# A change to a kernel

A Trainium2 kernel in raw Bass. Each change is traced through the code before it is run; then its result is given, and at the end why.

## The inputs

From the reference program:

~~~python
kernel_name = 'mk_xattn_ffn_d2_seqx_r4_a936d3'
~~~

The reference program's inputs, by name, type and shape:

~~~text
x: float32 [8, 256, 512]
ctx_2048: float32 [8, 256, 512]
mask_Bx1x2048_fk1: float32 [8, 1, 512]
mask_BxSx4224_bf0: bool [8, 256, 1056]
L0_xattn_Wq: float32 [256, 256]
L0_xattn_bq: float32 [256]
L0_xattn_Wk: float32 [256, 256]
L0_xattn_bk: float32 [256]
L0_xattn_Wv: float32 [256, 256]
L0_xattn_bv: float32 [256]
L0_ffn_weight1: bfloat16 [1408, 512]
L0_ffn_weight2: bfloat16 [1408, 512]
L0_ffn_weight3: bfloat16 [512, 1408]
L1_xattn_wq: float32 [512, 512]
L1_xattn_wk: float32 [512, 512]
L1_xattn_wv: float32 [512, 512]
L1_xattn_wo: float32 [512, 512]
L1_ffn_w1: float32 [1408, 512]
L1_ffn_w2: float32 [1408, 512]
L1_ffn_w3: float32 [512, 1408]
~~~

## The kernel

This version passes the check below. Parts that the changes do not touch are left out, as marked.

~~~python
from contextlib import ExitStack
import concourse.bass as bass
from concourse import mybir
F32 = mybir.dt.float32
BF16 = mybir.dt.bfloat16
FP16 = mybir.dt.float16
ALU = mybir.AluOpType
ACT = mybir.ActivationFunctionType
AX = mybir.AxisListType
P = 128
B = 8
S = 256
D = 512
F = 1408
DK = D // P
SK = S // P
# ... lines 17 to 41 left out
def wait(eng, sem, value):
    if isinstance(value, int) and value <= 0:
        return
    eng.wait_ge(sem, value)
# ... lines 46 to 52 left out
    def __init__(self, eng, sem, base=0):
        self.eng, self.sem, self.base, self.n = eng, sem, base, 0
# ... lines 55 to 58 left out
def make_tools(nc, ctx):
    def sb(name, shape, dt):
        return ctx.enter_context(nc.sbuf_tensor(name, shape, dt))
    def ps(name, shape, dt=F32):
        return ctx.enter_context(nc.psum_tensor(name, shape, dt))
    def sem(name):
        return ctx.enter_context(nc.semaphore(name))
    return sb, ps, sem
def weights_block(nc, keep, dram, A):
    early = ExitStack()
    sb, ps, sem = make_tools(nc, early)
# ... lines 70 to 75 left out
    keep["x_in"] = [sem(f"x_in2_{h}") for h in range(2)]
    keep["out_store"] = sem("out_store")
    scope = ExitStack()
    sb, ps, sem = make_tools(nc, scope)
    WIDE = BPP * QB
# ... lines 81 to 110 left out
    wq = keep["x_early"][:].bitcast(BF16)[:, 0:WIDE]
# ... lines 112 to 123 left out
    w_in = [sem(f"w_in{w}") for w in range(3)]
# ... lines 125 to 188 left out
    def sync(sp):
# ... lines 190 to 211 left out
        load(0, 3, FK, w_in[0])
        yield "first weight"
        load(1, 0, FK, w_in[1])
        peaks_round(0)
        load(2, 0, DK, w_in[2])
# ... lines 217 to 232 left out
    def scalar(act):
# ... lines 234 to 241 left out
        for u in range(UNITS):
            w, q = u // 4, u % 4
            act.wait_ge(clipped, u + 1)
            for j in range(NA):
# ... lines 246 to 248 left out
                nc.scalar.activation(sa[:, n % RING_A, :], wn[w][:, UNIT * q:UNIT * (q + 1)], ACT.Sign,
                                     bias=edge[:, j:j + 1]).then_inc(a_made, 1)
# ... lines 251 to 258 left out
    def tensor(pe):
        pe.wait_ge(const_b, 3)
        done = 0
        def side_job(n):
# ... lines 263 to 274 left out
            for e in range(m):
                last = nc.tensor.transpose(pt[:, P * e:P * (e + 1)], wq[:, c0 + P * e:c0 + P * (e + 1)],
# ... lines 277 to 304 left out
    def vector(dve):
        step = Chain(dve, chain)
# ... lines 307 to 311 left out
        def peaks(n):
            w, lo, hi = PEAKS[n]
            dve.wait_ge(w_in[w] if n else w_first, 16)
# ... lines 315 to 318 left out
        def prepare(u):
            w, q = u // 4, u % 4
            part = wn[w][:, UNIT * q:UNIT * (q + 1)]
            by = rpeak[:, w, UB * q:UB * (q + 1)].unsqueeze(2).broadcast_to([P, UB, QB])
# ... lines 323 to 338 left out
        def scalers(r):
# ... lines 340 to 344 left out
            mean_b = mean[:, v0:v1].unsqueeze(2).broadcast_to([SP_P, n, P])
            step(nc.vector.tensor_tensor(cen[:, v0:v1, :], pk[:, v0:v1, :], mean_b, ALU.subtract))
# ... lines 347 to 353 left out
            step(nc.vector.tensor_tensor(dq6, cen6, qf[:, two].unsqueeze(2).broadcast_to([SP_P, 2 * n, QB]), ALU.mult))
            step(nc.vector.tensor_scalar(qs[:, v0:v1, :], dq[:, v0:v1, :], ROUND, ROUND, ALU.add, ALU.subtract))
# ... lines 356 to 358 left out
            step(nc.vector.tensor_tensor(dq6, qs6, rq[:, two].unsqueeze(2).broadcast_to([SP_P, 2 * n, QB]), ALU.mult))
            nc.vector.tensor_tensor(rp[:, v0:v1, :], dq[:, v0:v1, :], mean_b, ALU.add).then_inc(rep_done, 1)
        def dequantise(u):
# ... lines 362 to 368 left out
            out = wq[:, UNIT * q:UNIT * (q + 1)]
            nc.vector.scalar_tensor_tensor(out[:, 0:512].rearrange("p (n e) -> p n e", e=QB),
                                           a[:, 0, :].rearrange("p (n e) -> p n e", e=QB), OFFSET,
                                           by[:, 0:8].unsqueeze(2).broadcast_to([P, 8, QB]), ALU.add, ALU.mult)
            nc.vector.scalar_tensor_tensor(out[:, 512:1408].rearrange("p (a n e) -> p a n e", a=2, e=QB),
                                           a[:, 1:3, 0:448].rearrange("p a (n e) -> p a n e", e=QB), OFFSET,
                                           by[:, 8:22].rearrange("p (a n) -> p a n", a=2).unsqueeze(3)
                                           .broadcast_to([P, 2, 7, QB]), ALU.add, ALU.mult).then_inc(unit_dve, 1)
# ... lines 377 to 404 left out
def attention_scales_of(keep):
    t = keep["att_scales"]
    return t[:, 0:6], t[:, 6:12], t[:, 12:14], t[:, 14:15], t[:, 15:16]
def early_tiles(keep):
    x = keep["x_early"][:, 0:2 * SK * D].rearrange("p (h k d) -> p h k d", h=2, d=D)
    xn = keep["x_early"][:, 2 * SK * D:3 * SK * D].rearrange("p (k d) -> p k d", d=D)
    return x, xn
def head_attention_block(nc, keep, dram, A):
    W = keep["weights"]
    with ExitStack() as ctx:
        ctx.enter_context(W["scope"])
        sb, ps, sem = make_tools(nc, ctx)
        wq = sb("wq", [P, SK, S], F32)
        wk = sb("wk", [P, SK, S], F32)
        wv = sb("wv", [P, SK, S], F32)
        bq = sb("bq", [P, SK], F32)
        bq4 = sb("bq4", [P, SK], F32)
        bk = sb("bk", [P, SK], F32)
        bv = sb("bv", [P, S], F32)
        halfpow = sb("halfpow", [P, SK], F32)
        pjunk = sb("pjunk", [P, 64], F32)
# ... lines 426 to 432 stand in the diff
        mv = sb("mv", [P, SK, 2], F32)
        rstd = sb("rstd", [P, SK], F32)
        mrow = sb("mrow", [P, D], F32)
        mall = sb("mall", [B, D], F32)
        mcol = sb("mcol", [P, DK, B], F32)
        msrc = sb("msrc", [P, DK], F32)
        splits = sb("splits", [P, 6 * D], F32)
        qf = [splits[:, D * i:D * (i + 1)] for i in range(2)]
        qp = [splits[:, D * (2 + i):D * (3 + i)].bitcast(FP16).rearrange("p (r t) -> p r t", r=2) for i in range(2)]
        qb = [splits[:, D * (2 + i):D * (3 + i)].bitcast(BF16).rearrange("p (r t) -> p r t", r=2) for i in range(2)]
        stacks = sb("stacks", [P, 2, NG * D], F32)
        Qs, Ks = (stacks[:, i].bitcast(FP16).rearrange("p (g s t) -> p g s t", g=NG, s=2) for i in range(2))
        Qb, Kb = (stacks[:, i].bitcast(BF16).rearrange("p (g s t) -> p g s t", g=NG, s=2) for i in range(2))
        mrows = sb("mask_rows", [B, 8, D], FP16)
        bks = sb("bks", [P, SK], F32)
        htops = sb("head_tops", [P, 8], F32)
        htop5 = sb("head_top5", [5, 8], F32)
        hbound = sb("head_bound", [P, 8], F32)
        hscale = sb("head_scale", [P, 8], F32)
        prob = W["prob"]
        vst = sb("vst", [P, DK, S], F32)
# ... lines 454 to 460 left out
        x2, xn2 = early_tiles(keep)
        xh, xl = keep["x_parts"][:, 0], keep["x_parts"][:, 1]
        hid_scale, ctx_top = keep["hid_scale"], keep["ctx_top"]
        rep_rows = tgt[0:SP_P, 0, 0:P].bitcast(BF16).rearrange("p (w j) -> p w j", w=2)
        one_row = tgt[0:1, 0, P:2 * P]
        ones5 = tgt[0:5, 0, 2 * P:3 * P]
        rep_top = tgt[0:SP_P, 1, 0:2]
        rep_two = tgt[0:1, 1, 2:4]
        hid_one = tgt[0:1, 1, 4:5]
        tops = tgt[:, 1, 8:13]
        top5 = tgt[0:5, 1, 16:17]
        diag5 = tgt[0:5, 1, 24:29]
        bound = tgt[:, 1, 32:37]
        inv = tgt[:, 1, 40:46]
        scale, unscale, kv_scale, s_scale, o_scale = attention_scales_of(keep)
        raw = [inputs[:].rearrange("p a k d -> p (a k d)"), splits[:, 0:4 * D]]
        turned2 = W["level"][0][:, 0:2, :]
        level = [W["level"][i][:, c, :] for i in range(2) for c in range(3)]
        pA, pB = level[0:3], level[3:6]
        pV, pM = W["pV"], W["pM"]
        mk, mr = xres[0:B, 0, :], xres[0:B, 1, :]
        flat_stacks = stacks[:].rearrange("p a n -> p (a n)")
        homes = ([flat_stacks[:, SK * D * i:SK * D * (i + 1)] for i in range(4)]
# ... lines 484 to 490 stand in the diff
        s = {n: sem(n) for n in names.split() if n != "out_store"}
        s["out_store"] = keep["out_store"]
        q_out = [sem(f"q_out{i}") for i in range(2)]
        filled = [sem(f"filled{i}") for i in range(NG)]
        maxrow = [sem(f"maxrow{i}") for i in range(NG)]
        x_t = A["x"].rearrange("b (k p) d -> b p k d", p=P)
        c_t = A["ctx"].rearrange("b (k p) d -> b p k d", p=P)
        x1_t = dram["x1"].rearrange("b (k p) d -> b p k d", p=P)
        m_row = A["mask"]
        FILL = 16 * 8
        LNCH = 3
        MISC = {
            (0, 0): [("q", 0, 1), ("k", 0, 1)], (0, 1): [("nm", 1, 0), None], (0, 2): [("t", 3, -1), None],
            (0, 3): [("o", 0, -1), ("o", 1, -1)],
            (1, 0): [("q", 1, 1), ("k", 1, 1)], (1, 1): [("nm", 2, 0), None], (1, 2): [("t", 0, 0), None],
            (2, 1): [("nm", 3, 0), None], (2, 2): [("t", 1, 0), None], (2, 3): [("v", 0, 1), ("v", 1, 1)],
            (3, 1): [("nm", 0, 1), None], (3, 2): [("t", 2, 0), None],
        }
        LAST = {(2, 1): [None, ("rep", 0, 0)], (2, 3): [None, ("one", 0, 0)], (3, 0): [("x", 0, 0), None],
                (3, 1): [("top", 0, 0), None], (3, 3): [("spread", 0, 0), None]}
        FIRST = {3: ("mask", 0, 0), 4: ("htop", 0, 0), 5: ("hspread", 0, 0), 6: ("q", 0, 0), 7: ("k", 0, 0), 8: ("q", 1, 0),
                 9: ("k", 1, 0), 10: ("v", 0, 0), 11: ("v", 1, 0)}
        def emptied(kind, i, n):
            if kind == "mask":
# ... lines 515 to 523 left out
            if kind == "t":
                return s["t_done"], 4 * n + i + 1
            if kind == "nm":
                return s["nm_act"], 4 * n + i + 1
# ... lines 528 to 535 left out
            return s["out_done"], 2 * n + i + 2
# ... lines 537 to 548 left out
            if at:
                return here[at - 1], b
            return (PROLOGUE[-1], b) if first else (steady[-1], b - 1)
        block = ctx.enter_context(nc.Block())
        def over_sequences(body):
            for b in range(B):
                body(b, b == 0, b == B - 1, b >= B - 2)
        @block.sync
        def _(sp):
            weights = W["sync"](sp)
            next(weights)
            sp.dma_start(mk, A["mask"].rearrange("b o t -> (b o) t")).then_inc(s["mask_in"], 16)
            sp.dma_start(mall[:], A["mask"].rearrange("b o t -> (b o) t")).then_inc(s["mall_in"], 16)
            next(weights)
            sp.dma_start(xin[:], x_t[0]).then_inc(s["x_in"], 16)
            for t, src in ((wq, "a0wqt"), (wk, "a0wkt"), (wv, "a0wvt")):
                sp.dma_start(t[:], A[src].rearrange("(k p) o -> p k o", p=P)).then_inc(s["w_in"], 16)
            for t, src in ((bq, "a0bq"), (bk, "a0bk")):
                sp.dma_start(t[:], A[src].rearrange("(k p) -> p k", p=P),
                             allow_slow_non_contiguous=True).then_inc(s["w_in"], 16)
            sp.dma_start(bv[:], A["a0bv"].partition_broadcast(P)).then_inc(s["w_in"], 16)
            def load_x(b):
# ... lines 571 to 578 stand in the diff
            def store_parts(b, ot):
                for n, to in enumerate((dram["q"], dram["k"])):
                    sp.wait_ge(s["q_pool"], 4 * b + 2 * ot + n + 1)
                    to = to[b, :, P * ot:P * (ot + 1), :].rearrange("r p t -> p r t")
                    high = to[:, 0:3:2, :] if n else to[:, 0:2, :]
                    sp.dma_start(high, qb[n][:, 0:1, :].broadcast_to([P, 2, D])).then_inc(q_out[n], 16)
                    sp.dma_start(to[:, 2 - n, :], qb[n][:, 1, :]).then_inc(q_out[n], 16)
            def fill(b, g):
                wait(sp, s["b_pe"], 64 * b + 16 * (g + 1) - 64)
                stored = 32 * (2 * b + g // 2 + 1)
                sp.wait_ge(q_out[0], stored)
                sp.wait_ge(q_out[1], stored)
                of = slice(4 * HD * g, 4 * HD * (g + 1))
                for h in range(2):
                    at = HALF * h
                    for to, src in ((Qb, dram["q"]), (Kb, dram["k"])):
                        parts = src[b, :, of, :].rearrange("r (d s h) t -> h r d s t", s=2, h=2)[h]
                        sp.dma_start(to[at:at + MASK_ROW, g, :, :], parts).then_inc(filled[g], 16)
                    rq, rk = dram["rowq"][b], dram["rowk"][b, 0:STACK - MASK_ROW]
                    sp.dma_start(Qb[at + MASK_ROW:at + MAX_ROW, g, :, :],
                                 rq.unsqueeze(1).broadcast_to([MASK_ROWS, 2, D])).then_inc(filled[g], 16)
                    sp.dma_start(Kb[at + MASK_ROW:at + STACK, g, :, :],
                                 rk.unsqueeze(1).broadcast_to([STACK - MASK_ROW, 2, D])).then_inc(filled[g], 16)
            def store_masks():
                rows = mrows[:].bitcast(BF16)
                for to, src, times in ((dram["rowq"][:, 0:3], rows[:, 0:1], 3), (dram["rowq"][:, 3:6], rows[:, 1:2], 3),
# ... lines 605 to 608 left out
                    if times > 1:
                        src = src.broadcast_to([B, times, D])
                    sp.dma_start(to, src).then_inc(s["mask_out"], 16)
            def load_attention_weights():
                sp.wait_ge(s["v_pe"], 2 * B)
                sp.wait_ge(q_out[0], 64 * B)
                sp.wait_ge(q_out[1], 64 * B)
                for i, n in enumerate(WAT):
                    wait(sp, s["topped"], i - 1)
# ... lines 618 to 620 left out
            load_ctx(0)
            next(weights)
            for lo, hi, home in ((0, 4, flat_stacks), (4, 7, splits[:]), (7, 8, homes[7])):
                sp.dma_start(home.rearrange("p (b k d) -> p b k d", k=SK, d=D),
                             A["ctx"][lo:hi].rearrange("b (k p) d -> p b k d", p=P)).then_inc(s["ctx_in"], 16)
            next(weights)
            load_x(1)
            sp.wait_ge(s["mask_done"], 1)
            store_masks()
            sp.wait_ge(s["mask_out"], 16 * 9)
            for ot in range(2):
                store_parts(0, ot)
                fill(0, 2 * ot)
                fill(0, 2 * ot + 1)
            load_ctx(1)
            load_mrow(1)
            def body(b, first, last, ending):
                if b == 4:
                    sp.wait_ge(s["out_store"], 16 * 3)
                    sp.wait_ge(W["turned_act"], W["turns"])
                    for h in range(2):
                        sp.dma_start(x2[:, h], x1_t[h]).then_inc(keep["x_in"][h], 16)
                if last:
# ... lines 644 to 649 stand in the diff
                    fill(b + 1, 0)
                if not first:
                    sp.wait_ge(s["out_done"], 2 * b + 1)
                    sp.dma_start(x1_t[b - 1], xres[:]).then_inc(s["out_store"], 16)
                if not last:
                    store_parts(b + 1, 1)
                    fill(b + 1, 1)
                if not last:
                    fill(b + 1, 2)
                sp.wait_ge(s["out_store"], 16 * (b + 1))
                sp.dma_start(xres[:], x_t[b]).then_inc(s["xr_in"], 16)
                if last:
# ... lines 662 to 668 stand in the diff
            sp.wait_ge(s["out_done"], 2 * B + 1)
            sp.dma_start(x1_t[B - 1], xres[:]).then_inc(s["out_store"], 16)
        @block.tensor
        def _(pe):
            held = []
            def run(kind, i, n):
                if kind == "x":
                    pe.wait_ge(s["max_done"], 64 * B)
                    pe.wait_ge(s["ln_done"], 2 * B + 2)
                    for k in range(DK):
                        for t in range(SK):
                            c = (k % 2) * S + t * P
                            x = nc.tensor.transpose(turned2[:, k // 2, c:c + P], xn2[:, t, P * k:P * (k + 1)], keep["identf"][:])
                    x.then_inc(s["x_turned"], 1)
                    return
                if held:
                    pe.wait_ge(*emptied(*held.pop()))
                held.append((kind, i, n))
                if kind == "mask":
                    pe.wait_ge(s["mall_in"], 16)
                    for tt in range(DK):
                        x = nc.tensor.transpose(pM[:, B * tt:B * (tt + 1)], mall[:, P * tt:P * (tt + 1)],
                                                keep["identf"][0:B, 0:B])
                    x.then_inc(s["mcol_pe"], 1)
                elif kind == "htop":
                    pe.wait_ge(s["htopped"], 5)
                    nc.tensor.matmul(pM[0:5, 0:P], htops[:, 0:5], keep["identf"][:], start=True,
                                     stop=True).then_inc(s["htop_pe"], 1)
                elif kind == "hspread":
                    pe.wait_ge(s["htop_diag"], 1)
                    nc.tensor.matmul(pM[:, 0:5], W["ones"][0:5, :], htop5[:, 1:6], start=True,
                                     stop=True).then_inc(s["hspread"], 1)
                elif kind in "qk":
                    if kind == "q":
# ... lines 703 to 709 stand in the diff
                    x.then_inc(s["q_pe"], 1)
                elif kind == "v":
# ... lines 712 to 718 stand in the diff
                    pe.wait_ge(s["av_act"], 4 * n + i + 1)
                    for tt in range(DK):
                        x = nc.tensor.transpose(pM[:, P * tt:P * (tt + 1)], U[:, P * tt:P * (tt + 1)],
                                                keep["identf"][:])
                    x.then_inc(s["t_pe"], 1)
                elif kind == "nm":
                    pe.wait_ge(s["nmp_done"], 4 * n + i + 1)
                    for tt in range(DK):
                        x = nc.tensor.matmul(pM[0:2 * G, P * tt:P * (tt + 1)], nmp[:, :, :, :, tt], keep["identb"][:],
                                             start=True, stop=True)
                    x.then_inc(s["nm_pe"], 1)
                elif kind == "rep":
                    pe.wait_ge(s["rep_peaked"], 1)
                    for w in range(2):
                        x = nc.tensor.matmul(pM[0:1, P * w:P * w + SP_P], rep_top[:, w:w + 1],
                                             keep["identf"][0:SP_P, 0:SP_P], start=True, stop=True)
                    x.then_inc(s["rep_turned"], 1)
                elif kind == "one":
                    pe.wait_ge(s["rep_peaked_one"], 1)
                    pe.wait_ge(s["scale_one"], 1)
                    nc.tensor.matmul(pM[:, 0:1], one_row, hid_one, start=True, stop=True).then_inc(s["scale_all"], 1)
# ... lines 740 to 746 left out
                else:
                    pe.wait_ge(s["t_done"], 4 * n + 4)
# ... lines 749 to 751 left out
                    x.then_inc(s["o_pe"], 1)
            def row_scores(b, g, u):
# ... lines 754 to 756 left out
                wait(pe, s["max_done"], n - 2)
# ... lines 758 to 761 left out
            def column_scores(b, g, c, j):
# ... lines 763 to 765 left out
                wait(pe, s["exp_done"], n - 2)
                rows = slice(HALF * (j % 2), HALF * (j % 2) + STACK)
                nc.tensor.matmul(pB[n % 3], Ks[rows, g, j // 2, P * c:P * (c + 1)], Qs[rows, g, j // 2, :],
                                 start=True, stop=True).then_inc(s["b_pe"], 1)
            def values(b, g, c):
                pe.wait_ge(s["exp_done"], 64 * b + 16 * g + 4 * c + 4)
                if c == 0:
                    wait(pe, s["av_act"], 4 * b + g)
# ... lines 774 to 777 left out
                x.then_inc(s["av_pe"], 1)
            for u in W["tensor"](pe):
                if u == 6:
                    pe.wait_ge(s["w_in"], 96)
# ... lines 782 to 819 left out
        def _(act):
            def q_evac(b, i, which=(0, 1)):
                for n in which:
                    act.wait_ge(s["q_pe"], 4 * b + 2 * i + n + 1)
                    if n == 0:
                        act.wait_ge(s["hscaled"], 1)
                    wait(act, s["q_pool"], 4 * b + 2 * i + n - 1)
                    nc.scalar.activation(qf[n][:], pM[:], ACT.Identity, bias=(bks if n else bq4)[:, i:i + 1],
                                         scale=hscale[:, 2 - n:3 - n]).then_inc(s["q_act"], 1)
            def nm_evac(b, g):
                act.wait_ge(s["nm_pe"], 4 * b + g + 1)
                if g >= 2:
                    act.wait_ge(maxrow[g - 2], 32 * (b + 1))
                else:
                    wait(act, maxrow[g + 2], 32 * b)
                nc.scalar.activation(nrow[g % 2][:], pM[0:2 * G, :], ACT.Copy).then_inc(s["nm_act"], 1)
            def exps(b, g, c, half):
                for j in (2 * half, 2 * half + 1):
                    act.wait_ge(s["b_pe"], 64 * b + 16 * g + 4 * c + j + 1)
                    if j == 0:
                        wait(act, s["av_pe"], 16 * b + 4 * (g - 1) + c + 1)
                    nc.scalar.activation(prob[:, c, j, :], pB[(64 * b + 16 * g + 4 * c + j) % 3], ACT.Exp,
                                         scale=hscale[:, 5:6]).then_inc(s["exp_done"], 1)
            def av_evac(b, g):
                act.wait_ge(s["av_pe"], 16 * b + 4 * g + 4)
                wait(act, s["t_pe"], 4 * b + g)
                nc.scalar.activation(U[:], pV[:], ACT.Copy).then_inc(s["av_act"], 1)
# ... lines 847 to 884 left out
        def _(pool):
            W["gpsimd"](pool)
            carry = Carrier(nc.gpsimd, pjunk)
            nc.gpsimd.memset(halfpow[:], -0.5)
            nc.gpsimd.memset(pjunk[:], 0.0).then_inc(s["const_ln"], 1)
            nc.gpsimd.memset(vt[:], 0.0).then_inc(s["vt_zero"], 1)
            pool.wait_ge(s["vt_zero"], 1)
            nc.gpsimd.memset(vt[:, :, :, :, HD:HD + 1], 1.0).then_inc(s["vt_zero"], 1)
            pool.wait_ge(s["vt_zero"], 2)
            pool.wait_ge(s["const_ln"], 1)
            def ln_pow(b):
                pool.wait_ge(s["ln_var"], b + 1)
                wait(pool, s["ln_done"], 2 * b)
                nc.gpsimd.tensor_tensor(rstd[:], mv[:, :, 1], halfpow[:], ALU.pow).then_inc(s["ln_rstd"], 1)
            def split(b, i, which=(0, 1)):
                for n in which:
# ... lines 901 to 904 left out
                    wait(pool, q_out[n], 32 * (2 * b + i))
                    wait(pool, s["q_pool"], e)
# ... lines 907 to 909 left out
                    nc.gpsimd.tensor_scalar(qp[n][:, 0, :], qf[n], 1.0, 0.0, ALU.mult, ALU.add).then_inc(s["plch"], 1)
                    pool.wait_ge(s["plch"], e + 1)
                    nc.gpsimd.tensor_tensor(qp[n][:, 1, :], qf[n], qp[n][:, 0, :], ALU.subtract).then_inc(s["q_pool"], 1)
            def value_group(b, g):
                if g == 0:
                    pool.wait_ge(s["mcol_set"], 1)
                    wait(pool, s["vt_ready"], 4 * b)
                    nc.gpsimd.tensor_copy(msrc[:], mcol[:, :, b]).then_inc(s["msrc_set"], 1)
                    pool.wait_ge(s["msrc_set"], b + 1)
                    pool.wait_ge(s["v_dve"], 2 * b + 2)
                wait(pool, s["av_pe"], 16 * b + 4 * (g - 1))
                carry()
                for c in range(DK):
                    x = nc.gpsimd.tensor_scalar(vt[:, g % 2, c, :, 0:HD],
                                                vst[:, c, 4 * HD * g:4 * HD * (g + 1)].rearrange("p (j d) -> p j d", d=HD),
                                                msrc[:, c:c + 1], 1.0, ALU.mult, ALU.mult)
                    x.then_inc(s["vt_ready"] if c == DK - 1 else s["vcopy"], 1)
            def max_rows(b, g):
                pool.wait_ge(s["nm_act"], 4 * b + g + 1)
                wait(pool, s["b_pe"], 64 * b + 16 * g - 48)
                for h in range(2):
                    pool.dma_start(Qb[HALF * h + MAX_ROW:HALF * h + STACK, g, :, :],
                                   nrow[g % 2][G * h:G * (h + 1), :].bitcast(BF16)).then_inc(maxrow[g], 16)
            mask_step = Chain(pool, s["mask_chain"])
            def copy(a, src):
                return nc.gpsimd.tensor_scalar(a, src, 1.0, 0.0, ALU.mult, ALU.add)
            def mask_parts(src, n):
# ... lines 937 to 954 stand in the diff
            value_group(0, 0)
            max_rows(0, 0)
            def body(b, first, last, ending):
                for g in range(NG):
                    if not last and g < 2:
                        split(b + 1, g, (0,))
                    if g < NG - 1:
                        max_rows(b, g + 1)
                    elif not last:
                        max_rows(b + 1, 0)
                    if g < NG - 1:
                        value_group(b, g + 1)
                    elif not last:
                        value_group(b + 1, 0)
                    if not last and g < 2:
                        split(b + 1, g, (1,))
                    if g == 2 and not ending:
                        ln_pow(b + 2)
                    if g >= 2 and last:
                        ln_pow(B + g - 2)
            over_sequences(body)
        @block.vector
        def _(dve):
            def ln_stats(b):
                dve.wait_ge(s["x_in"], 16 * (b + 1))
                for k in range(SK):
                    nc.vector.bn_stats(st[:, k, :], xin[:, k, :]).then_inc(s["ln_stat"], 1)
                for k in range(SK):
                    dve.wait_ge(s["ln_stat"], 4 * b + k + 1)
                    carry()
                    nc.vector.bn_aggr(mv[:, k, :], st[:, k, :]).then_inc(s["ln_stat"], 1)
                dve.wait_ge(s["ln_stat"], 4 * b + 4)
                nc.vector.tensor_scalar(mv[:, :, 1], mv[:, :, 1], LN_EPS, None, ALU.add).then_inc(s["ln_var"], 1)
            def dense_norm(h):
                b = B + h
                dve.wait_ge(keep["x_in"][h], 16)
                for k in range(SK):
                    nc.vector.bn_stats(st[:, k, :], x2[:, h, k, :]).then_inc(s["ln_stat"], 1)
                for k in range(SK):
                    dve.wait_ge(s["ln_stat"], 4 * b + k + 1)
                    carry()
                    nc.vector.bn_aggr(mv[:, k, :], st[:, k, :]).then_inc(s["ln_stat"], 1)
                dve.wait_ge(s["ln_stat"], 4 * b + 4)
                nc.vector.tensor_scalar(mv[:, :, 1], mv[:, :, 1], LN_EPS, None, ALU.add).then_inc(s["ln_var"], 1)
                dve.wait_ge(s["ln_rstd"], b + 1)
                if h:
                    dve.wait_ge(s["x_turned"], 1)
                for k in range(SK):
                    nc.vector.tensor_scalar(xn2[:, k, :], x2[:, h, k, :], mv[:, k, 0:1], rstd[:, k:k + 1],
                                            ALU.subtract, ALU.mult).then_inc(s["ln_done"], 1)
            def dense_low():
                dve.wait_ge(s["x_high"], 1)
                nc.vector.scalar_tensor_tensor(xl.rearrange("p k t -> p (k t)"), turned2.rearrange("p a b -> p (a b)"), XS,
                                               xh.rearrange("p k t -> p (k t)"), ALU.mult,
                                               ALU.subtract).then_inc(s["x_low"], 1)
# ... lines 1010 to 1021 left out
            def attention_scales():
# ... lines 1023 to 1027 left out
                step(nc.vector.scalar_tensor_tensor(inv[:, 4:6], bound[:, 0:2], float(D),
                                                    bound[:, 4:5].broadcast_to([P, 2]), ALU.mult, ALU.max))
# ... lines 1030 to 1065 left out
            def ln_apply(b):
                dve.wait_ge(s["ln_rstd"], b + 1)
                wait(dve, s["q_pe"], 4 * b - 1)
                for k in range(SK):
                    nc.vector.tensor_scalar(tgt[:, k, :], xin[:, k, :], mv[:, k, 0:1], rstd[:, k:k + 1],
                                            ALU.subtract, ALU.mult).then_inc(s["ln_done"], 1)
            def head_tops():
                dve.wait_ge(s["w_in"], 96)
                for n, t in enumerate((wq[:].rearrange("p k o -> p (k o)"), wk[:].rearrange("p k o -> p (k o)"), bq[:], bk[:])):
# ... lines 1075 to 1077 left out
                dve.wait_ge(s["ctx_summed"], B)
                nc.vector.tensor_reduce(htops[:, 4:5], ctx_top[:], AX.X, ALU.max).then_inc(s["htopped"], 1)
            def head_top():
                dve.wait_ge(s["htop_pe"], 1)
                nc.vector.tensor_reduce(htop5[:, 0:1], pM[0:5, 0:P], AX.X, ALU.max).then_inc(s["htop_read"], 1)
                dve.wait_ge(s["htop_read"], 1)
                nc.vector.tensor_scalar(htop5[:, 1:6], keep["identf"][0:5, 0:5], htop5[:, 0:1], None,
                                        ALU.mult).then_inc(s["htop_diag"], 1)
            def head_scales():
                step = Chain(dve, s["hs_chain"])
                dve.wait_ge(s["hspread"], 1)
                nc.vector.tensor_scalar(hbound[:, 0:5], pM[:, 0:5], 1.0e-15, None, ALU.max).then_inc(s["hbound_read"], 1)
                dve.wait_ge(s["hbound_read"], 1)
                step(nc.vector.scalar_tensor_tensor(hbound[:, 5:6], hbound[:, 0:1], 8192.0, hbound[:, 2:3], ALU.mult, ALU.add))
                step(nc.vector.scalar_tensor_tensor(hbound[:, 6:7], hbound[:, 4:5], 1.0 * P, hbound[:, 1:2], ALU.mult, ALU.mult))
                step(nc.vector.tensor_tensor(hbound[:, 6:7], hbound[:, 6:7], hbound[:, 3:4], ALU.add))
                step(nc.vector.reciprocal(hbound[:, 5:7], hbound[:, 5:7]))
                bits = hbound[:, 5:7].bitcast(mybir.dt.int32)
                step(nc.vector.tensor_scalar(bits, bits, 0x7F800000, None, ALU.bitwise_and))
                step(nc.vector.tensor_scalar(hscale[:, 0:2], hbound[:, 5:7], 2.0 ** 13, MASK_BY, ALU.mult, ALU.min))
                step(nc.vector.tensor_scalar(hscale[:, 2:3], hscale[:, 0:1], 0.25, None, ALU.mult))
                step(nc.vector.scalar_tensor_tensor(hscale[:, 3:4], hscale[:, 0:1], MASK_BY, hscale[:, 1:2], ALU.mult, ALU.mult))
# ... lines 1100 to 1107 stand in the diff
                    if u == 0:
                        wait(dve, s["nmp_done"], 4 * b + g - 1)
                    h, half, tt = row_unit(u)
                    nc.vector.tensor_reduce(nmx[:, g % 2, h, half, tt:tt + 1], pA[(64 * b + 16 * g + u) % 3], AX.X, ALU.max,
                                            negate=True).then_inc(s["max_done"], 1)
            def max_parts(b, g):
                e = 4 * b + g
                src = nmx[:, g % 2]
                dve.wait_ge(s["max_done"], 16 * (e + 1))
                wait(dve, s["nm_pe"], e)
                nc.vector.tensor_scalar(nmp[:, :, 0], src, 1.0 / MAX_BY, None, ALU.mult).then_inc(s["nm_a"], 1)
                dve.wait_ge(s["nm_a"], e + 1)
                nc.vector.scalar_tensor_tensor(nmp[:, :, 1], src, 1.0 / MAX_BY, nmp[:, :, 0], ALU.mult,
                                               ALU.subtract).then_inc(s["nmp_done"], 1)
            def v_evac(b, i):
                dve.wait_ge(s["v_pe"], 2 * b + i + 1)
                if i == 0:
                    wait(dve, s["vt_ready"], 4 * b)
                for k in range(2):
                    x = nc.vector.tensor_tensor(vst[:, 2 * i + k, :], pM[:, S * k:S * (k + 1)], bv[:], ALU.add)
                    x.then_inc(s["v_dve"] if k else s["dch"], 1)
            def normalise(b, g):
                e = 4 * b + g
                dve.wait_ge(s["t_pe"], e + 1)
                t4 = pM[:].rearrange("p (t j c) -> p t j c", t=DK, c=32)
                nc.vector.reciprocal(rs[:], t4[:, :, :, HD]).then_inc(s["t_a"], 1)
                dve.wait_ge(s["t_a"], 2 * e + 1)
                nc.vector.tensor_tensor(rs[:], rs[:], mcol[:, :, b].unsqueeze(2).broadcast_to([P, DK, G]),
                                        ALU.mult).then_inc(s["t_a"], 1)
                dve.wait_ge(s["t_a"], 2 * e + 2)
                if g == 0:
                    wait(dve, s["o_pe"], 2 * b)
                nc.vector.tensor_tensor(O[:, :, 4 * HD * g:4 * HD * (g + 1)].rearrange("p t (j d) -> p t j d", d=HD),
                                        t4[:, :, :, 0:HD], rs[:].unsqueeze(3).broadcast_to([P, DK, G, HD]),
                                        ALU.mult).then_inc(s["t_done"], 1)
            def residual(b, which=(0, 1)):
                for i in which:
                    if i == 0:
                        dve.wait_ge(s["xr_in"], 16 * (b + 1))
                    dve.wait_ge(s["o_pe"], 2 * b + i + 1)
                    nc.vector.tensor_tensor(xres[:, i, :], pM[:], xres[:, i, :], ALU.add).then_inc(s["out_done"], 1)
            carry = Carrier(nc.vector, vjunk)
            step0 = Chain(dve, s["dch"])
            step0(nc.vector.memset(vjunk[:], 0.0))
            nc.vector.memset(start_junk[:, 0:1], 0.0).then_inc(s["out_done"], 1)
            nc.vector.memset(start_junk[:, 1:2], 0.0).then_inc(s["out_store"], 16)
# ... lines 1154 to 1222 left out
def dense_block(nc, keep, dram, A, out):
    with ExitStack() as ctx:
        ctx.enter_context(keep["early"])
        sb, ps, sem = make_tools(nc, ctx)
        UNIT = FK * D // 4
        wat = {n: sb("w1" + n, [P, 2, DK, D], FP16) for n in ("q", "k", "v", "o")}
        halfpow = sb("halfpow2", [P, 2], F32)
# ... lines 1230 to 1260 left out
        bias = sb("bias", [P, SK], F32)
# ... lines 1262 to 1265 left out
        x_in, stored = keep["x_in"], keep["out_store"]
# ... lines 1267 to 1276 left out
        ln_var = sem("ln_var2")
        ln_rstd = sem("ln_rstd2")
        ln_done = sem("ln_done2")
# ... lines 1280 to 1318 left out
        def find(kind, l, h, i=0):
# ... lines 1320 to 1367 left out
        def _(sp):
# ... lines 1369 to 1372 left out
            def load_chunk(n, again):
# ... lines 1374 to 1379 left out
                for lo, hi, src in runs(n):
                    dst = (wf_again if again else wf)[n % 2][:, lo:hi]
                    if len(src.shape) == 3:
                        dst = dst.rearrange("p (k d) -> p k d", d=D)
                    sp.dma_start(dst, src).then_inc(wf_in[n % 2], 16)
# ... lines 1385 to 1396 left out
            def load_context(it, i):
                wait(sp, ctx_low, 4 * it + i - 1)
                src = (ct_src, c_src)[i // 2][2 * it + i % 2]
                sp.dma_start(stage[i % 2][:].rearrange("p (k n) -> p k n", n=src.shape[-1]), src).then_inc(stage_in[i % 2], 16)
            def body(it, last=False):
# ... lines 1402 to 1408 left out
                for h in range(2):
# ... lines 1410 to 1412 left out
                    if not last:
                        sp.dma_start(x[:, h], x_src[2 * it + 2 + h]).then_inc(x_in[h], 16)
# ... lines 1415 to 1419 left out
        def _(pe):
# ... lines 1421 to 1429 left out
            def turn(it, l, h, ps_, ln_no):
                pe.wait_ge(ln_done, ln_no)
# ... lines 1432 to 1436 left out
            def product(it, job, ps_):
                kind, l, h, i = job
                if kind == "up":
                    if i == 0:
                        wait(pe, dve_did, turn_count("dve", it, l, h))
# ... lines 1442 to 1467 left out
                if kind in "qk":
                    if kind == "k":
                        wait(pe, dve_did, turn_count("dve", it, 1, h))
# ... lines 1471 to 1547 left out
        def _(act):
            def part(it, n, job, count):
                kind, l, h, i = job
                src = bank[n % 4]
                act.wait_ge(made, count)
                flat = src[:].rearrange("p a b -> p (a b)")
                if kind == "turn":
                    y = nc.scalar.activation(xh.rearrange("p k t -> p (k t)"), flat, ACT.Copy, scale=XS)
                elif kind == "up":
                    m = UPS[i][1]
                    wait(act, dve_did, dve_at(it, n) - 1)
                    y = nc.scalar.activation(th[:, 0:m, :], src[:, 0:m, 0:S], ACT.Tanh, scale=0.5 / XS)
                elif kind in ("q", "k", "v", "pt", "av"):
                    y = nc.scalar.activation(halves(kind, h, 0), flat, ACT.Copy, scale=by(kind))
                else:
                    act.wait_ge(dve_did, dve_at(it, n))
                    for t in range(SK):
                        y = nc.scalar.activation(pr[h][:, t, :], src[:, t, :], ACT.Exp, bias=bias[:, t:t + 1],
# ... lines 1566 to 1602 left out
        def _(pool):
            pool.wait_ge(stored, 16 * B + 16)
            nc.gpsimd.memset(halfpow[:], -0.5).then_inc(const, 1)
            pool.wait_ge(const, 1)
            def power(n):
                pool.wait_ge(ln_var, n + 1)
                wait(pool, ln_done, 2 * n)
                nc.gpsimd.tensor_tensor(rstd[:], mv[:, :, 1], halfpow[:], ALU.pow).then_inc(ln_rstd, 1)
# ... lines 1611 to 1614 left out
        def _(dve):
            def norm(it, l, h, step):
                idx = ln_index(it, l, h)
                if l == 0:
                    dve.wait_ge(x_in[h], 16 * (it + 1))
# ... lines 1620 to 1626 left out
                nc.vector.tensor_scalar(mv[:, :, 1], mv[:, :, 1], LN_EPS, None, ALU.add).then_inc(ln_var, 1)
                dve.wait_ge(ln_rstd, idx + 1)
                order = [(0, 0), (0, 1), (1, 0), (1, 1), (2, 0), (2, 1)]
                p = order.index((l, h))
                if p:
                    wait(dve, made, turn_count("made", it, *order[p - 1]))
                else:
                    wait(dve, made, turn_count("made", it, 2, 1) - N if not isinstance(it, int) or it else 0)
                for k in range(SK):
                    nc.vector.tensor_scalar(xn[:, k, :], x[:, h, k, :], mv[:, k, 0:1], rstd[:, k:k + 1],
                                            ALU.subtract, ALU.mult).then_inc(ln_done, 1)
            def part(it, n, job, count, acount, step):
                kind, l, h, i = job
                src = bank[n % 4]
                flat = src[:].rearrange("p a b -> p (a b)")
                if kind == "turn":
                    dve.wait_ge(act_did, acount)
                    nc.vector.scalar_tensor_tensor(xl[:].rearrange("p k t -> p (k t)"), flat, XS,
                                                   xh[:].rearrange("p k t -> p (k t)"), ALU.mult,
                                                   ALU.subtract).then_inc(dve_did, 1)
                elif kind == "up":
                    f0, m = UPS[i]
                    dve.wait_ge(act_did, acount)
                    a, b_ = src[:, 0:m, 0:S], src[:, 0:m, S:2 * S]
                    if i == 0:
                        o = find("down", l, 1 - h)
                        wait(dve, made, made_at(it, o) if h else made_at(it, o) - N)
                    if l == 0:
# ... lines 1655 to 1657 left out
                        nc.vector.scalar_tensor_tensor(hid0[:, 1, f0:f0 + m, :], hv[:, 0:m], hid_scale[:, 0:1],
                                                       hid0[:, 0, f0:f0 + m, :], ALU.mult,
                                                       ALU.subtract).then_inc(dve_did, 1)
                    else:
                        step(nc.vector.scalar_tensor_tensor(ga[:, 0:m], th[:, 0:m], 1.0, b_, ALU.add, ALU.mult))
                        step(nc.vector.tensor_scalar(hid1[:, 0, f0:f0 + m, :], ga[:, 0:m], 0.5 * HS / XS, None, ALU.mult))
                        nc.vector.scalar_tensor_tensor(hid1[:, 1, f0:f0 + m, :], ga[:, 0:m], 0.5 * HS / XS,
                                                       hid1[:, 0, f0:f0 + m, :], ALU.mult,
                                                       ALU.subtract).then_inc(dve_did, 1)
# ... lines 1667 to 1672 left out
                elif kind == "s":
                    dve.wait_ge(made, count)
                    step(nc.vector.tensor_reduce(mx[:], src[:], AX.X, ALU.max, negate=True))
                    nc.vector.tensor_scalar(bias[:], mx[:], s_scale, None, ALU.mult).then_inc(dve_did, 1)
                elif kind in ("q", "k", "v", "pt", "av"):
                    dve.wait_ge(act_did, acount)
                    nc.vector.scalar_tensor_tensor(halves(kind, h, 1), flat, by(kind), halves(kind, h, 0), ALU.mult,
                                                   ALU.subtract).then_inc(dve_did, 1)
                else:
# ... lines 1682 to 1684 left out
                    for t in range(SK):
                        y = nc.vector.scalar_tensor_tensor(x[:, h, t, :], src[:, t, :], rinv[:, t:t + 1], x[:, h, t, :],
# ... lines 1687 to 1689 left out
            def weight_low(n):
                i = WAT.index(n)
                dve.wait_ge(w_high, list(SPLIT_AFTER.values()).index(n) + 1)
                nc.vector.scalar_tensor_tensor(wat[n][:, 1].rearrange("p k e -> p (k e)"), raw[n], scale[:, i:i + 1],
                                               wat[n][:, 0].rearrange("p k e -> p (k e)"), ALU.mult,
                                               ALU.subtract).then_inc(w_low, 1)
            def context_low(it, i):
                dst, c = context(i)
                dve.wait_ge(ctx_high, 4 * it + i + 1)
                nc.vector.scalar_tensor_tensor(dst[:, 1].rearrange("p a b -> p (a b)"), stage[i % 2][:], scale[:, c:c + 1],
                                               dst[:, 0].rearrange("p a b -> p (a b)"), ALU.mult,
                                               ALU.subtract).then_inc(ctx_low, 1)
# ... lines 1702 to 1710 left out
            def ternary(n, step):
# ... lines 1712 to 1715 left out
                nc.vector.scalar_tensor_tensor(out, wf_again[n % 2], thr[:, t:t + 1], out, ALU.is_gt,
                                               ALU.subtract).then_inc(tern, 1)
# ... lines 1718 to 1767 left out
        sb, ps, sem = make_tools(nc, ctx)
# ... lines 1769 to 1796 left out
def kernel(**inputs):
# ... lines 1798 to 1802 left out
    for name, of in list(_INS.items()) + list(_TURNED.items()):
        a = laid_out(name, np.asarray(inputs[of]))
        arrays[f"in_{name}"] = a
        A[name] = nc.dram_tensor(f"in_{name}", a.shape, mybir.dt.from_np(a.dtype), kind="ExternalInput").ap()
# ... lines 1807 to 1810 left out
~~~

## The check

Each version is built for the chip and then run in the instruction-level simulator with its race detector on. The run must end, and the outputs must be finite and agree with the reference within bounds. A version can fail by a data race, a semaphore race, a deadlock, NaN or inf, wrong values, a read of memory that it has not written, or a refusal by the build. The simulator fills memory that was never written with NaN and refuses most reads of bytes that still belong to an earlier tile.

## Change 1, to the kernel above

~~~diff
--- before.py
+++ after.py
@@ -426,7 +426,9 @@
         vjunk = sb("vjunk", [P, 64], F32)
         start_junk = sb("start_junk", [P, 2], F32)
         inputs = sb("inputs", [P, 2, SK, D], F32)
-        xin, cx = inputs[:, 0], inputs[:, 1]
+        xin = inputs[:, 0]
+        cx_other = sb("cx_other", [P, SK, D], F32)
+        cx = [inputs[:, 1], cx_other[:]]
         xres = sb("xres", [P, SK, D], F32)
         tgt = sb("tgt", [P, SK, D], F32)
         st = sb("st", [P, SK, 6], F32)
@@ -484,7 +486,7 @@
                  + [splits[:, SK * D * i:SK * D * (i + 1)] for i in range(3)] + [vst[:].rearrange("p k d -> p (k d)")])
         names = ("w_in const_ln x_in  cx_in cx_read xr_in xr_read out_done out_store ln_stat ln_var ln_rstd ln_done "
                  "mrow_in mrow_read mall_in mcol_pe mcol_set msrc_set q_pe q_act q_mul q_pool q_store v_pe v_dve vt_ready a_pe max_done "
-                 "nm_a nmp_done nm_pe nm_act b_pe exp_done av_pe av_act t_pe t_a t_done o_pe bias dch plch vt_zero vcopy "
+                 "nm_a nmp_done nm_pe nm_act b_pe exp_done av_pe av_act t_pe t_a t_done o_pe dch plch vt_zero vcopy "
                  "mask_in mask_chain mask_done mask_out rep_in rep_peaked rep_turned rep_read rep_peaked_one scale_chain scale_one scale_all scale_done "
                  "x_turned x_high x_low ctx_in ctx_summed htopped htop_pe htop_read htop_diag hspread hbound_read hs_chain hscaled topped top_pe top_read top_diag top_spread bound_read att_chain ones_set")
         raw_in = [sem(f"raw_in{i}") for i in range(2)]
@@ -571,8 +573,8 @@
                 wait(sp, s["ln_done"], 2 * b)
                 sp.dma_start(xin[:], x_t[b]).then_inc(s["x_in"], 16)
             def load_ctx(b):
-                wait(sp, s["v_pe"], 2 * b)
-                sp.dma_start(cx[:], c_t[b]).then_inc(s["cx_in"], 16)
+                wait(sp, s["v_pe"], 2 * (b - 1))
+                sp.dma_start(cx[b % 2], c_t[b]).then_inc(s["cx_in"], 16)
             def load_mrow(b):
                 wait(sp, s["mrow_read"], 4 * b)
                 sp.dma_start(mrow[:], m_row[b, 0].partition_broadcast(P)).then_inc(s["mrow_in"], 16)
@@ -644,6 +646,7 @@
                     sp.wait_ge(s["q_pe"], 4 * B)
                     sp.dma_start(rep_rows, dram["rep"][0:2].rearrange("w (p j) -> p w j", p=SP_P)).then_inc(s["rep_in"], 16)
                 if not ending:
+                    load_ctx(b + 2)
                     load_x(b + 2)
                 if not last:
                     store_parts(b + 1, 0)
@@ -662,7 +665,6 @@
                     load_attention_weights()
                 if not ending:
                     load_mrow(b + 2)
-                    load_ctx(b + 2)
                 if not last:
                     fill(b + 1, 3)
             over_sequences(body)
@@ -703,7 +705,7 @@
                         pe.wait_ge(s["ln_done"], 2 * n + 2)
                     else:
                         pe.wait_ge(s["cx_in"], 16 * (n + 1))
-                    w, src = (wq, tgt) if kind == "q" else (wk, cx)
+                    w, src = (wq, tgt) if kind == "q" else (wk, cx[n % 2])
                     for k in range(SK):
                         x = nc.tensor.matmul(pM[:], w[:, k, P * i:P * (i + 1)], src[:, k, :],
                                              start=(k == 0), stop=(k == SK - 1))
@@ -712,7 +714,7 @@
                     for sc in range(2):
                         for k in range(SK):
                             x = nc.tensor.matmul(pM[:, S * sc:S * (sc + 1)],
-                                                 cx[:, k, P * (2 * i + sc):P * (2 * i + sc + 1)], wv[:, k, :],
+                                                 cx[n % 2][:, k, P * (2 * i + sc):P * (2 * i + sc + 1)], wv[:, k, :],
                                                  start=(k == 0), stop=(k == SK - 1))
                     x.then_inc(s["v_pe"], 1)
                 elif kind == "t":
@@ -937,18 +939,17 @@
                 mask_step(copy(mrows[:, n, :], src))
                 mask_step(nc.gpsimd.tensor_tensor(src, src, mrows[:, n, :], ALU.subtract))
                 mask_step(copy(mrows[:, n + 1, :], src))
-                mask_step(nc.gpsimd.tensor_tensor(mrows[:, n + 2, :], src, mrows[:, n + 1, :], ALU.subtract))
+                return nc.gpsimd.tensor_tensor(mrows[:, n + 2, :], src, mrows[:, n + 1, :], ALU.subtract)
             nc.gpsimd.memset(mrows[:, 7, :], MAX_BY)
             mask_step(nc.gpsimd.memset(mrows[:, 0, :], 1.0))
             pool.wait_ge(s["mask_in"], 16)
             mask_step(nc.gpsimd.tensor_scalar(mr, mk, -1.0, NEG / MASK_BY, ALU.add, ALU.mult))
-            mask_parts(mr, 1)
+            mask_step(mask_parts(mr, 1))
             ln_pow(0)
             pool.wait_ge(s["hscaled"], 1)
             mask_step(nc.gpsimd.tensor_scalar(mrows[:, 0, :], mrows[:, 0, :], hscale[0:B, 3:4], 1.0, ALU.mult, ALU.mult))
             mask_step(nc.gpsimd.tensor_scalar(mk, mk, hscale[0:B, 3:4], 1.0, ALU.mult, ALU.mult))
-            mask_parts(mk, 4)
-            nc.gpsimd.tensor_copy(msrc[:], halfpow[:, 0:1].broadcast_to([P, DK])).then_inc(s["mask_done"], 1)
+            mask_parts(mk, 4).then_inc(s["mask_done"], 1)
             split(0, 0)
             split(0, 1)
             ln_pow(1)
@@ -1100,8 +1101,7 @@
                 step(nc.vector.reciprocal(hscale[:, 4:5], hscale[:, 3:4]))
                 step(nc.vector.tensor_scalar(hscale[:, 5:6], hscale[:, 4:5], MASK_BY, None, ALU.mult))
                 step(nc.vector.tensor_scalar(bq4[:], bq[:], hscale[:, 2:3], None, ALU.mult))
-                step(nc.vector.tensor_scalar(bks[:], bk[:], hscale[:, 1:2], None, ALU.mult))
-                nc.vector.memset(start_junk[:, 0:1], 0.0).then_inc(s["hscaled"], 1)
+                nc.vector.tensor_scalar(bks[:], bk[:], hscale[:, 1:2], None, ALU.mult).then_inc(s["hscaled"], 1)
             def maxima(b, g, u0, n):
                 for u in range(u0, u0 + n):
                     dve.wait_ge(s["a_pe"], 64 * b + 16 * g + u + 1)
~~~

### Trace

1. The hunks in order.
   - Hunk 1: `cx` becomes a list of two buffers, `inputs[:, 1]` and a new `cx_other` of [128, 2, 512] F32, 4096 bytes per partition.
   - Hunk 2: the semaphore name `bias` leaves `names`.
   - Hunk 3: `load_ctx(b)` waits `v_pe` 2*(b-1) and writes `cx[b % 2]`, counting on the one semaphore `cx_in`.
   - Hunks 4 and 5: `load_ctx(b + 2)` moves from the end of SP's body to its start.
   - Hunks 6 and 7: the k and v matmuls read `cx[n % 2]`.
   - Hunk 8: `mask_parts` returns its last subtract. That instruction raises `mask_done` in the second call; the `tensor_copy` into `msrc` goes.
   - Hunk 9: the `bks` instruction raises `hscaled`; the `start_junk` memset goes.

2. Hunk 1, space and aliases. The growth is 4 KiB per partition; the total cannot be formed from the printed allocations. The other user of `inputs[:, 1]` is `raw[0]`, which covers all of `inputs`. `load_attention_weights` first waits `v_pe` 2*B = 16, so the last reads of both buffers are over. `cx_other` has no alias in the printed lines. The matmul operands keep dtype F32, 128 partitions and unit step. Nothing illegal appears here.

3. Hunk 2. Is `s["bias"]` used anywhere? The printed head attention code has no such use; the `bias` of the dense block is an SBUF tensor. The left-out lines cannot be judged.

4. Hunk 9. Does `hscaled` still cover all of the scales and biases? Each earlier instruction after the first, which raises `hbound_read` and is waited for, goes through `step = Chain(dve, s["hs_chain"])`, whose body is left out but which orders dependent steps elsewhere on the same engine. The last one writes `bks` and raises `hscaled` on its own completion. ScalarE's `q_evac` waits `hscaled` 1 before it reads `bks` or `bq4`. The removed memset carried no data, and `start_junk[:, 0:1]` is written again at DVE start for `out_done`. The increment now sits on the producer itself, so this closes.

5. Hunk 8. `mask_parts(mr, 1)` returns an instruction that the caller passes to `mask_step`: the chain is as before. In `mask_parts(mk, 4)` the three earlier steps are chained, and the last subtract writes `mrows[:, 6, :]` and raises `mask_done`. SP waits `mask_done` 1 before `store_masks`. Row 7 comes from an unsemaphored memset at the start, but it is earlier in the Pool stream. `msrc` loses its first write: `value_group(0, 0)` writes it in full from `mcol` and waits `msrc_set` 1 before any read. No NaN is read.

6. Hunks 3, 6 and 7, write after read. Sequence b+2 goes to slot b % 2, last read by k(b) and v(b). `load_ctx(b + 2)` waits `v_pe` 2*(b+1).
   - b = 0: `load_ctx(2)` waits 2, so v(0, 0) and v(0, 1) are complete. `FIRST` puts k at 7 and 9 and v at 10 and 11, so k(0) is over as well, since matmuls complete in program order.
   - b = 3: `load_ctx(5)` waits 8, which is v(0) to v(3), both halves.
   - b = 5: `load_ctx(7)` waits 12, which is v(0) to v(5). `ending` is true from b = 6.

   The slot is free each time.

7. Deadlock from the earlier position. SP at body 0 waits for v(0), which the PE prologue gives. At body b it waits for v(b), which `MISC` (2, 3) issues in body b-1. For v(b), SP has to have issued `load_ctx(b)`, two trips before, and in body b-1 the fills that the PE waits for ahead of v(b). The printed lines show no cycle.

8. Read after write: does the matmul wait still name its own load? `pe.wait_ge(s["cx_in"], 16 * (n + 1))` for k(1) waits 32. Increments come from `load_ctx(0)`, 16, `load_ctx(1)`, 16, and `load_ctx(2)`, 16, all on one semaphore. The question is which of them can be in flight together.
   - Load 0 against load 1: SP runs `store_parts(0, 0)` first, which waits `q_pool` 2 with n = 1. That needs k(0, 0), which waited `cx_in` 16. Load 0 has landed, so this pair is ordered.
   - Load 1 against load 2: after `load_ctx(1)` SP issues `load_mrow(1)` and enters body(0). b is 0, so the `b == 4` and `last` branches are skipped. `load_ctx(2)` then waits only `v_pe` 2. v(0) reads slot 0 and rests on `cx_in` 16. Nothing there requires load 1 to have landed.

9. So loads 1 and 2 can both be in flight, with `cx_in` at 16. Each DMA adds 16 through its separate engines. If load 1 has posted 10 and load 2 has posted 6, `cx_in` is 32 and k(1, 0) starts on `cx[1]` while part of it is missing. Being on the same SP queue does not help: the Trainium skill's DMA page says that completion is not FIFO per issuing engine, that two DMAs in flight on one semaphore can satisfy a wait early, and that each in-flight slot needs its own semaphore.

10. Does a later trip differ? In body b, load b+2 is issued after v(b), but k(b+1), which waits 16*(b+2) for load b+1, runs in body b itself. SP's waits in body b-1, `store_parts(b, 0)` and `store_parts(b, 1)`, prove k(b), hence load b. The pair is unordered on trip 0; later trips also have the `q_out` waits of `fill` between the two loads.

11. Did the earlier wait close this? It was `v_pe` 2*b for `load_ctx(b)`: load 2 needed v(1), which needed load 1 through `cx_in` 32. That link went with the relaxed wait. `load_x(b + 2)` beside it keeps its link: it waits `ln_done` 2*(b+2), so ln_apply(b+1) has consumed load b+1. Other double-buffered loads in the code, `x_in` per h and `wf_in[n % 2]`, have a semaphore per slot.

12. Weighing. The mask, `hscaled` and slot reuse changes all close. What remains is `cx_in`: increments of two unordered DMAs can meet the wait for 32, and perhaps for each later value. It is present in the program's ordering whatever the timing, and a detector would meet it at load 2 against k(1). The data race on `cx[1]` is its consequence, and actual wrong values would need an unlucky schedule. The forecast is a semaphore race.

Verdict before the run: it fails with a semaphore race (chance of passing: 7 in 100).

### Result

The version failed with a semaphore race.

~~~text
SemaphoreRace: PE (I-1664) waits for semaphore $138 cx_in >= 32, which can be met by SP (I-154) (incremented it to 32) and also by SP (I-158) (incremented it to 48): on hardware the wait may pass after either.
~~~

## Trying a fix

Steps 8 to 10 found this fault. I-1664 is k(1, 0), whose wait on `cx_in` is for 32; I-154 fits `load_ctx(1)`, which takes the count to 32, and I-158 fits `load_ctx(2)`, which takes it to 48. A semaphore per slot separates them.

~~~diff
--- before.py
+++ after.py
@@ -485,5 +485,5 @@
         homes = ([flat_stacks[:, SK * D * i:SK * D * (i + 1)] for i in range(4)]
                  + [splits[:, SK * D * i:SK * D * (i + 1)] for i in range(3)] + [vst[:].rearrange("p k d -> p (k d)")])
-        names = ("w_in const_ln x_in  cx_in cx_read xr_in xr_read out_done out_store ln_stat ln_var ln_rstd ln_done "
+        names = ("w_in const_ln x_in  cx_read xr_in xr_read out_done out_store ln_stat ln_var ln_rstd ln_done "
                  "mrow_in mrow_read mall_in mcol_pe mcol_set msrc_set q_pe q_act q_mul q_pool q_store v_pe v_dve vt_ready a_pe max_done "
                  "nm_a nmp_done nm_pe nm_act b_pe exp_done av_pe av_act t_pe t_a t_done o_pe dch plch vt_zero vcopy "
@@ -494,4 +494,5 @@
         s["out_store"] = keep["out_store"]
         q_out = [sem(f"q_out{i}") for i in range(2)]
+        cx_in = [sem(f"cx_in{i}") for i in range(2)]
         filled = [sem(f"filled{i}") for i in range(NG)]
         maxrow = [sem(f"maxrow{i}") for i in range(NG)]
@@ -575,5 +576,5 @@
             def load_ctx(b):
                 wait(sp, s["v_pe"], 2 * (b - 1))
-                sp.dma_start(cx[b % 2], c_t[b]).then_inc(s["cx_in"], 16)
+                sp.dma_start(cx[b % 2], c_t[b]).then_inc(cx_in[b % 2], 16)
             def load_mrow(b):
                 wait(sp, s["mrow_read"], 4 * b)
@@ -705,5 +706,5 @@
                         pe.wait_ge(s["ln_done"], 2 * n + 2)
                     else:
-                        pe.wait_ge(s["cx_in"], 16 * (n + 1))
+                        pe.wait_ge(cx_in[n % 2], 16 * (n // 2 + 1))
                     w, src = (wq, tgt) if kind == "q" else (wk, cx[n % 2])
                     for k in range(SK):
~~~

k(n) waits for 16 * (n // 2 + 1) on its slot. The next load there, `load_ctx(n + 2)`, waits for v(n), which follows k(n) on the PE, so its increments come after that wait. One semaphore goes and two come. A left-out use of `s["cx_in"]` would break the build, and a second fault may have been hidden, perhaps around `mask_done`; both seem unlikely. Chance of passing: 88 in 100.

The patched version passed the check.

The run confirms that the patched version builds and passes the check; it was not run on a chip. The patch cures the fault: each slot counts only its own loads, and the next load there waits for v(n). It gives up no overlap and no part of the change, at the price of one more semaphore. That no left-out line uses `s["cx_in"]` was the forecast's guess, and the pass bears it out for the lines that the check builds.

## Why change 1 failed

The rule that decides the case is on the Trainium skill's DMA page: a load's parts finish independently, so two DMAs in flight on one semaphore can pass a wait early. Before the change, load 2 waited `v_pe` 4, hence v(1), hence load 1 landed; that kept the loads apart.

A chip can be harmed: k(1) may read part of `cx[1]` before it lands. That outcome is not run.

The trace in hindsight. The forecast before the first run was right. Steps 8 and 9 decided it, and step 11 names the lost link correctly. Step 12 goes too far with "each later value": the last wait, 128 for k(7), needs all eight loads and no later load can help to meet it, and the message shows only the wait for 32. The patched version keeps the `mask_done`, `hscaled` and two-buffer edits, which settles the doubts of steps 2 to 7 for the check: the unformed space total, the unseen uses of `bias`, and the SP and PE order, where left-out lines were involved. Step 4 also rested on the unprinted body of `Chain`.

To carry over. When a load is relaxed to run one buffer further ahead, check whether its old wait also kept two loads on one completion semaphore from being in flight together while a wait there counts only the earlier one; if so, either give each slot its own semaphore and count, or order the later load's increments after the wait on the earlier load, or after the earlier load has landed.
